# A change to a kernel

A Trainium2 kernel in raw Bass. Each change is traced through the code before it is run; then its result is given, and at the end why.

## The inputs

From the reference program:

~~~python
kernel_name = 'mk_conv_preact_d4_conv_nchw384_d9e6d1'
~~~

The reference program's inputs, by name, type and shape:

~~~text
x: float32 [8, 384, 32, 32]
L0_conv_w_qkv: float32 [1152, 384]
L0_conv_w_proj: float32 [384, 384]
L0_conv_b_proj: float32 [384]
L1_conv_ln1_g: float32 [384]
L1_conv_ln1_b: float32 [384]
L1_conv_Lambda: float32 [192, 2]
L1_conv_Bmat: float32 [192, 384, 2]
L1_conv_Cmat: float32 [384, 192, 2]
L1_conv_D: float32 [384]
L1_conv_log_step: float32 [192]
L1_conv_ln2_g: float32 [384]
L1_conv_ln2_b: float32 [384]
L1_conv_W_enc: float32 [768, 384]
L1_conv_W_dec: float32 [384, 384]
L2_conv_w77: float32 [384, 1, 7, 7]
L2_conv_b77: float32 [384]
L2_conv_w53: float32 [384, 1, 5, 3]
L2_conv_b53: float32 [384]
L2_conv_w35: float32 [384, 1, 3, 5]
L2_conv_b35: float32 [384]
L2_conv_w7w: float32 [384, 1, 1, 7]
L2_conv_w7h: float32 [384, 1, 7, 1]
L2_conv_w5w: float32 [384, 1, 1, 5]
L2_conv_w5h: float32 [384, 1, 5, 1]
L3_conv_Wk: float32 [384, 384]
L3_conv_Wv: float32 [384, 384]
L3_conv_Wr: float32 [384, 384]
L3_conv_Wo: float32 [384, 384]
L3_conv_ln_g: float32 [384]
L3_conv_ln_b: float32 [384]
L3_conv_w_param: float32 [384]
L3_conv_u: float32 [384]
L3_conv_conv_w: float32 [384, 384, 3, 3]
L3_conv_bn_g: float32 [384]
L3_conv_bn_b: float32 [384]
L3_conv_gamma_g: float32 [1, 384, 1, 1]
L3_conv_gamma_s: float32 [1, 384, 1, 1]
~~~

## The kernel

This version passes the check below. Parts that the changes do not touch are left out, as marked.

~~~python
from contextlib import ExitStack
import numpy as np
import concourse.bass as bass
from concourse import mybir
F32 = mybir.dt.float32
F32R = mybir.dt.float32r
ALU = mybir.AluOpType
ACT = mybir.ActivationFunctionType
AX = mybir.AxisListType
P = 128
HALF = 512
BANKS = 8
# ... lines 13 to 15 left out
    def __init__(self, sem, per=None, head=0):
        self.sem, self.per, self.head, self.count = sem, per, head, 0
    def next(self):
        self.count += 1
        return self.sem
# ... lines 21 to 23 left out
    def at(self, nth, i=None):
        assert self.per is None or nth <= self.per
        if i is None:
            return nth
        assert nth + self.head >= 1
        return i * self.per + nth + self.head
# ... lines 30 to 61 left out
        self.both = sb(name + "_both", [P, 2], F32)
# ... lines 63 to 75 left out
        nc, both = self.nc, self.both
# ... lines 77 to 100 left out
HEAD = 48
HEADS = 8
B, C, T = 8, 384, 1024
CT = C // P
def attention_layer(nc, const, x_in, x_out, w_qkv, w_proj, b_proj):
# ... lines 106 to 108 left out
    N = HEADS * UNITS
    RING, SLOTS, LAG = 4, 4, 2
# ... lines 111 to 113 left out
    PIECES = 4 * CT
    LATE = 2
    EARLY = PIECES - LATE
    PIECE_AT = {}
    for n in range(PIECES):
        head, part = ((0, n) if n < LATE else (3 + (n - LATE) // 2, (n - LATE) % 2))
# ... lines 120 to 122 left out
    AHEAD, BEHIND = 2, 2
# ... lines 124 to 130 left out
    with ExitStack() as ctx:
        def sb(name, shape, dt=F32):
            return ctx.enter_context(nc.sbuf_tensor(name, shape, dt))
        def signal(name, per=None, head=0):
            return Signal(ctx.enter_context(nc.semaphore(name)), per, head)
# ... lines 136 to 163 left out
        m_psum = ctx.enter_context(nc.psum_tensor("m_psum", [P, 4, HALF], F32))
# ... lines 165 to 199 left out
        TURNS = [(t, name) for t in range(CT) for name in ("k", "q", "v")] + [(pair, "proj") for pair in range(PAIRS)]
# ... lines 201 to 390 left out
        def _(dve):
# ... lines 392 to 421 left out
            def row_max(g, tile, i):
# ... lines 423 to 425 left out
                source = pair_of(other_pair(g, tile, i)).rearrange("p a b -> p (a b)")
                nc.vector.tensor_reduce(maxima[:, g % 2, tile:tile + 1], source,
                                        AX.X, ALU.max, negate=True).then_inc(rows_max.next(), 1)
            def low_values(tile, i):
                dve.wait_ge(v_kept.sem, v_kept.at(tile + 1, i))
                source = m_psum[:, 2 + tile % 2, 0:C].rearrange("p (h d) -> p h d", d=HEAD)
                nc.vector.tensor_tensor(v[:, tile, :, 64:64 + HEAD], source, as_f32(v[:, tile, :, 0:HEAD]),
                                        ALU.subtract).then_inc(v_low.next(), 1)
# ... lines 434 to 456 left out
            for n, (t, name) in enumerate(TURNS[:SPLITS]):
                high, low = weights[name]
                dve.wait_ge(high_kept.sem, high_kept.at(n + 1))
                nc.vector.tensor_tensor(low[:, t, :], BANKS_OF[n % BANKS], as_f32(high[:, t, :]), ALU.subtract).then_inc(low_kept.next(), 1)
# ... lines 461 to 469 left out
            def batch_pass(i, last):
                for h in range(HEADS):
                    for n in range(UNITS):
# ... lines 473 to 498 left out
                        if at in VECTOR_LOWS:
                            u = h * UNITS + n
                            dve.wait_ge(exped.sem, exped.at(u + 1, i))
                            nc.vector.tensor_tensor(probs_lo[:, u % RING, :], probs[:, u % RING, :], as_f32(probs_hi[:, u % RING, :]),
                                                    ALU.subtract).then_inc(vector_low.next(), 1)
# ... lines 504 to 525 left out
        def _(pe):
            pe.sem_inc(*weighed.lead())
            def turn(n):
                part, name = TURNS[n]
# ... lines 530 to 536 left out
                for m in range(CT):
                    if name == "proj":
                        source = proj_rows[:, m, 2 * part:2 * part + 2, :].rearrange("p a b -> p (a b)")
                    else:
                        source = qkv_rows[:, CT * ("q", "k", "v").index(name) + m, part::CT]
# ... lines 542 to 575 left out
            def row_scores(g, tile, i):
                if tile == 0:
                    pe.wait_ge(head_loaded[g % 2], head_total(g, i, 80))
                place, other = (g - AHEAD, tile), other_pair(g, tile, i)
# ... lines 580 to 634 left out
            pe.wait_ge(qk_low.sem, qk_low.at(EARLY))
# ... lines 636 to 640 left out
            def batch_pass(i, last):
# ... lines 642 to 661 left out
                else:
                    pe.wait_ge(qk_low.sem, qk_low.at(piece(EARLY - 1, 1, i), i))
# ... lines 664 to 691 left out
class ChannelNorm:
# ... lines 693 to 701 left out
    def tensor_mean(self, psum, summed, half):
        return self.nc.tensor.matmul(psum[:, half, :], self.col_mean, summed[:, half * HALF:(half + 1) * HALF], start=True, stop=True)
    def over_tiles(self, ap):
        return ap.unsqueeze(1).broadcast_to([P, CT, HALF])
    def vector_centre(self, x, half):
        cols = x[:, :, half * HALF:(half + 1) * HALF]
        return self.nc.vector.tensor_tensor(cols, cols, self.over_tiles(self.mean_psum[:, half, :]), ALU.subtract)
    def scalar_square(self, squares, x, half):
        cols = slice(half * HALF, (half + 1) * HALF)
# ... lines 711 to 713 left out
    def scalar_exp(self, half):
        return self.nc.scalar.activation(self.inv[:, half, :], self.inv[:, half, :], ACT.Exp, scale=-0.5)
    def vector_scale(self, x, half):
# ... lines 717 to 723 stand in the diff
    TURN = 6.283185
    TO_ONE = 12582912.0
    TO_HIGH = 1536.0
    RING = 4
    with ExitStack() as ctx:
        def sb(name, shape, dt=F32):
            return ctx.enter_context(nc.sbuf_tensor(name, shape, dt))
        def signal(name, per=None, head=0):
            return Signal(ctx.enter_context(nc.semaphore(name)), per, head)
        b_w = sb("b_w", [P, CT, TILES, P])
        c_w = sb("c_w", [P, TILES, C])
        enc_w = sb("enc_w", [P, CT, 2 * C])
        dec_w = sb("dec_w", [P, CT, C])
        rows = {n: sb(n + "_c", [P, CT]) for n in ("ln1_g", "ln1_b", "ln2_g", "ln2_b", "D")}
        tables = sb("tables", [P, 2, J, T])
        decay = sb("decay", [P, J])
# ... lines 740 to 742 left out
        xres = sb("xres1", [P, CT, T])
        f1 = [sb(f"f1_{n}", [P, CT, T]) for n in range(2)]
# ... lines 745 to 751 stand in the diff
        out_stats = sb("out_stats", [P, 6, 6])
        psum = ctx.enter_context(nc.psum_tensor("psum1", [P, RING, HALF], F32))
# ... lines 754 to 757 left out
        def flat(tile, first, count):
            whole = tile[:, :, :].rearrange("p t n -> p (t n)")
            return whole[:, first:first + count]
# ... lines 761 to 767 stand in the diff
        count, times, high, low, whole = u[:, 0, :].bitcast(mybir.dt.int32), u[:, 1, :], u[:, 2, :], u[:, 3, :], z[:, 0, :]
        lam = sb("lam", [P, J, 2])
# ... lines 770 to 775 stand in the diff
        with nc.cleanup_on_exit(), ExitStack() as setup:
            lam_loaded, b_loaded, c_loaded, w_loaded, params = (nc.alloc_semaphore(n) for n in (
# ... lines 778 to 784 stand in the diff
            block = setup.enter_context(nc.Block())
            @block.sync
            def _(sp):
# ... lines 788 to 796 left out
                sp.dma_start(c_rows, w["Cmat"].rearrange("(p m) s e -> p m (s e)", m=CT)).then_inc(c_loaded, 16)
# ... lines 798 to 801 left out
                sp.wait_ge(x_loaded, 16)
            @block.gpsimd
# ... lines 804 to 813 stand in the diff
                act.wait_ge(lam_loaded, 16 * 2 * len(places))
                nc.scalar.activation(stride, log_step[:, :], ACT.Exp).then_inc(s.next(), 1)
                act.wait_ge(v.sem, v.at(1))
                nc.scalar.activation(r, a, ACT.Exp).then_inc(s.next(), 1)
                act.wait_ge(v.sem, v.at(SMALL))
                nc.scalar.activation(trig[:, :, :], trig[:, :, :], ACT.Sin, scale=TURN).then_inc(s.next(), 1)
                for n in range(CT * 3 + TILES + CT):
                    act.wait_ge(turned.sem, turned.at(n + 1))
                    source = psum[:, n % RING, 0:C]
                    if n < CT * 3:
                        t, which = n // 3, n % 3
                        target = dec_w[:, t, :] if which == 2 else enc_w[:, t, which * C:(which + 1) * C]
                        nc.scalar.copy(target, source).then_inc(kept.next(), 1)
                    elif n < CT * 3 + TILES:
                        if n == CT * 3:
                            act.wait_ge(v.sem, v.at(GAINS))
                        k = n - CT * 3
# ... lines 831 to 837 stand in the diff
                def do(ins):
                    ins.then_inc(v.next(), 1)
                    dve.wait_ge(v.sem, v.at(v.count))
                V.memset(eps[:, :], LN_EPS)
                dve.wait_ge(s.sem, s.at(1))
                do(V.tensor_tensor(a, re, stride, ALU.mult))
                do(V.tensor_tensor(f, im, stride, ALU.mult))
                do(V.tensor_scalar(f, f, 1.0 / (2.0 * np.pi), None, ALU.mult))
                do(V.tensor_scalar(trig[:, 0, :], f, 0.25, None, ALU.add))
                V.tensor_scalar(s2, f, TO_ONE, TO_ONE, ALU.add, ALU.subtract).then_inc(v.next(), 1)
                do(V.tensor_scalar(s1, trig[:, 0, :], TO_ONE, TO_ONE, ALU.add, ALU.subtract))
                do(V.tensor_tensor(trig[:, 0, :], trig[:, 0, :], s1, ALU.subtract))
                V.tensor_scalar(f_high, f, TO_HIGH, TO_HIGH, ALU.add, ALU.subtract).then_inc(v.next(), 1)
                do(V.tensor_tensor(trig[:, 1, :], f, s2, ALU.subtract))
                assert v.count == SMALL
                do(V.tensor_tensor(f_low, f, f_high, ALU.subtract))
                do(V.tensor_tensor(s1, f, f, ALU.mult))
                do(V.tensor_scalar(keep[:, 0:1], s1[:, 0:1], 0.0625, 2.0, ALU.is_lt, ALU.mult))
# ... lines 856 to 862 stand in the diff
                do(V.reciprocal(size, size))
# ... lines 864 to 868 left out
                do(V.tensor_tensor(s1, nr, re, ALU.mult))
                do(V.tensor_tensor(s2, ni, im, ALU.mult))
                do(V.tensor_tensor(s1, s1, s2, ALU.add))
                do(V.tensor_tensor(gain[:, 0, :], s1, size, ALU.mult))
                do(V.tensor_tensor(s1, ni, re, ALU.mult))
                do(V.tensor_tensor(s2, nr, im, ALU.mult))
                do(V.tensor_tensor(s1, s1, s2, ALU.subtract))
                do(V.tensor_tensor(gain[:, 1, :], s1, size, ALU.mult))
# ... lines 877 to 888 stand in the diff
                                                   ALU.mult, sign).then_inc(bar.next(), 1)
                    dve.wait_ge(bar.sem, bar.at(bar.count))
            @block.tensor
            def _(pe):
                pe.wait_ge(w_loaded, 16 * 3)
                for n in range(CT * 3 + TILES + CT):
                    if n >= RING:
                        pe.wait_ge(kept.sem, kept.at(n - RING + 1))
                    if n < CT * 3:
                        t, which = n // 3, n % 3
                        sources = [(dec_rows if which == 2 else enc_rows[:, which])[:, m, t::CT] for m in range(CT)]
                    elif n < CT * 3 + TILES:
                        k = n - CT * 3
# ... lines 902 to 918 stand in the diff
            "gn_moments", "gn_groups", "gn_var", "gn_rstd", "gn_shift"))
# ... lines 920 to 924 left out
        summed_x1, summed_sq1, summed_x2, summed_sq2 = (signal(n, 4) for n in ("summed_x1", "summed_sq1", "summed_x2", "summed_sq2"))
# ... lines 926 to 932 stand in the diff
        y_product = signal("y_product", 2 * CT)
# ... lines 934 to 939 left out
        res_added = signal("res_added", 2)
# ... lines 941 to 947 stand in the diff
        for i in range(-1, B):
            if i + 1 < B:
                ORDER += [("b", i + 1, n) for n in range(2 * TILES)]
            if i >= 1:
                ORDER += [("dec", i - 1, n) for n in range(EARLY, 2 * CT)]
            if i >= 0:
                ORDER += [("enc", i, n) for n in range(4 * CT)] + [("dec", i, n) for n in range(early(i))]
# ... lines 955 to 961 stand in the diff
            return slice(half * HALF, (half + 1) * HALF)
        def batch(i):
            return 0 <= i < B
        block = ctx.enter_context(nc.Block())
        @block.sync
        def _(sp):
            def store(i):
                sp.wait_ge(out_made.sem, out_made.at(2 * CT, i))
                sp.dma_start(x_out[i:i + 1].rearrange("a (p t) n -> p (a t n)", t=CT), xres[:, :, :].rearrange("p t n -> p (t n)")).then_inc(stored, 16)
            for i in range(-3, B):
                if i == 0:
                    sp.dma_start(xres[:, :, :].rearrange("p t n -> p (t n)"), x_in[0:1].rearrange("a (p t) n -> p (a t n)", t=CT)).then_inc(res_loaded, 16)
                if batch(i + 3) and i + 3 > 0:
                    sp.wait_ge(xin_free.sem, xin_free.at(i + 3))
                    sp.dma_start(xin[:, :], x_in[i + 3:i + 4].rearrange("a (p t) n -> p (a t n)", t=CT)).then_inc(x_loaded, 16)
                if i >= 1:
# ... lines 978 to 980 left out
                    sp.dma_start(xres[:, :, :].rearrange("p t n -> p (t n)"), x_in[i:i + 1].rearrange("a (p t) n -> p (a t n)", t=CT)).then_inc(res_loaded, 16)
# ... lines 982 to 1002 left out
        def _(act):
            def group_norm(i):
# ... lines 1005 to 1009 left out
                for t in range(CT):
                    nc.scalar.activation(f1[i % 2][:, t, :], xin[:, t * T:(t + 1) * T], ACT.Identity,
                                         scale=gn.rstd[:, :], bias=gn.shift[:, :]).then_inc(normed.next(), 1)
                act.wait_ge(normed.sem, normed.at(CT, i))
                act.sem_inc(xin_free.next(), 1)
            def squares(norm, target, source, centred, squared, i):
                for half in range(2):
                    act.wait_ge(centred.sem, centred.at(half + 1, i))
                    norm.scalar_square(target, source, half).then_inc(squared.next(), 1)
# ... lines 1019 to 1025 left out
            def affine(at, g, b, scaled, made, i):
                for half in range(2):
                    act.wait_ge(scaled.sem, scaled.at(half + 1, i))
# ... lines 1029 to 1034 stand in the diff
                    if n >= 2:
                        act.wait_ge(hid_made.sem, hid_made.at(n - 1, i))
                    nc.scalar.activation(gate[:, n % 2, :], bank("enc", i, 2 * n), ACT.Gelu).then_inc(gated.next(), 1)
            for i in range(-2, B):
                if batch(i) or batch(i + 2):
                    nc.scalar.preload_act_table_set("natural_log_exp_and_others")
                if batch(i + 2):
# ... lines 1042 to 1051 stand in the diff
                if batch(i):
                    gates(i, 0, 2)
                if batch(i + 2):
                    affine(f1[i % 2], rows["ln1_g"], rows["ln1_b"], scaled1, f1_made, i + 2)
# ... lines 1056 to 1064 stand in the diff
                        at = y[:, n % CT, cols(n // CT)]
                        nc.scalar.activation(at, at, ACT.Gelu).then_inc(y_gelu.next(), 1)
        @block.vector
        def _(dve):
# ... lines 1069 to 1081 left out
            def scale(norm, at, inv_made, scaled, i):
# ... lines 1083 to 1085 left out
            def table(j):
                V = nc.vector
                def do(ins):
                    ins.then_inc(table_step.next(), 1)
                    dve.wait_ge(table_step.sem, table_step.now())
# ... lines 1091 to 1093 left out
                do(V.tensor_scalar(whole, high, TO_ONE, TO_ONE, ALU.add, ALU.subtract))
                do(V.tensor_tensor(high, high, whole, ALU.subtract))
                do(V.scalar_tensor_tensor(high, times, f_low[:, j:j + 1], high, ALU.mult, ALU.add))
                for n, quarter in enumerate((0.25, 0.0)):
                    do(V.tensor_scalar(low, high, quarter, None, ALU.add))
                    do(V.tensor_scalar(whole, low, TO_ONE, TO_ONE, ALU.add, ALU.subtract))
                    last = V.tensor_tensor(tables[:, n, j, :], low, whole, ALU.subtract)
                    if n == 0:
                        do(last)
# ... lines 1103 to 1109 stand in the diff
                base = TURNS_IN * half
                if half == 1:
                    dve.wait_ge(turned_in.sem, turned_in.at(base, i))
# ... lines 1113 to 1131 stand in the diff
                nc.vector.tensor_tensor(to[2], to[2], more[2], ALU.add).then_inc(turned_in.next(), 1)
            def scan(i, k):
                dve.wait_ge(turned_in.sem, turned_in.at(2 * TURNS_IN, i))
                nc.vector.tensor_tensor_scan(z[:, k, :], decay[:, k // 2:k // 2 + 1].broadcast_to([P, T]), u[:, k, :], 0.0,
                                             ALU.mult, ALU.add).then_inc(scanned.next(), 1)
            def turn_out(i, n):
                cos, sin = ([tables[:, m, j, :] for j in range(J)] for m in range(2))
                if n == 0:
                    dve.wait_ge(scanned.sem, scanned.at(CT, i))
                if n == 4:
# ... lines 1142 to 1147 stand in the diff
                                  (prod[:, 1, :], z[:, 0, :], sin[0], ALU.mult),
# ... lines 1149 to 1155 stand in the diff
                dve.wait_ge(gated.sem, gated.at(n + 1, i))
                dve.wait_ge(hidden.sem, hidden.at(2 * n + 2, i))
                nc.vector.tensor_tensor(hid[:, m, cols(half)], gate[:, n % 2, :], bank("enc", i, 2 * n + 1), ALU.mult).then_inc(hid_made.next(), 1)
            def add_residual(i, half):
                dve.wait_ge(res_loaded, 16 * (i + 1))
                dve.wait_ge(f_made.sem, f_made.at(CT * (half + 1), i))
                nc.vector.tensor_tensor(xres[:, :, cols(half)], xres[:, :, cols(half)], y[:, :, cols(half)], ALU.add).then_inc(res_added.next(), 1)
            def outputs(i, first, end):
                for n in range(first, end + 1):
                    if n < end:
# ... lines 1166 to 1168 left out
                        nc.vector.tensor_tensor(xres[:, m, cols(half)], xres[:, m, cols(half)], bank("dec", i, n), ALU.add).then_inc(out_made.next(), 1)
                    if n > first:
                        last = n - 1
                        dve.wait_ge(out_made.sem, out_made.at(n, i))
                        nc.vector.bn_stats(out_stats[:, last, :], xres[:, last % CT, cols(last // CT)]).then_inc(step.next(), 1)
# ... lines 1174 to 1190 left out
            def activations(i):
                for n in range(2 * CT + 2):
                    if n < 2 * CT:
                        m, half = n % CT, n // CT
                        dve.wait_ge(y_product.sem, y_product.at(n + 1, i))
                        nc.vector.scalar_tensor_tensor(y[:, m, cols(half)], f1[i % 2][:, m, cols(half)], rows["D"][:, m:m + 1],
                                                       bank("c", i, n), ALU.mult, ALU.add).then_inc(y_plain.next(), 1)
# ... lines 1198 to 1204 left out
            for i in range(-3, B):
                here, after, third = batch(i), batch(i + 1), batch(i + 2)
# ... lines 1207 to 1255 left out
                if after:
                    activations(i + 1)
        @block.tensor
        def _(pe):
            def wait_for_bank(kind, i, n):
                place = PLACE[kind, i, n]
                if place < RING:
                    return
# ... lines 1264 to 1269 stand in the diff
                    pe.wait_ge(out_made.sem, out_made.at(m + 1, j))
                else:
# ... lines 1272 to 1277 left out
            def fill_b(i, half, first, last):
                pe.wait_ge(f1_made.sem, f1_made.at(CT * (half + 1), i))
                for k in range(first, last):
                    n = TILES * half + k
                    wait_for_bank("b", i, n)
                    for t in range(CT):
                        ins = nc.tensor.matmul(bank("b", i, n), b_w[:, t, k, :], f1[i % 2][:, t, cols(half)],
                                               start=(t == 0), stop=(t == CT - 1))
                    ins.then_inc(u_product.next(), 1)
# ... lines 1287 to 1307 left out
            def fill_c(i):
                pe.wait_ge(turned_out.sem, turned_out.at(TURNS_OUT, i))
                for n in range(2 * CT):
                    m, half = n % CT, n // CT
                    wait_for_bank("c", i, n)
                    for k in range(TILES):
                        ins = nc.tensor.matmul(bank("c", i, n), c_w[:, k, m * P:(m + 1) * P], u[:, k, cols(half)],
                                               start=(k == 0), stop=(k == TILES - 1))
                    ins.then_inc(y_product.next(), 1)
            def sums(norm, psum_at, summed, made, signal_to, i):
                for half in range(2):
                    pe.wait_ge(made.sem, made.at(2 * half + 2, i))
                    norm.tensor_mean(psum_at, summed, half).then_inc(signal_to.next(), 1)
            for i in range(-2, B):
                here, after, third = batch(i), batch(i + 1), batch(i + 2)
                if third:
                    groups(i + 2)
                if after:
                    fill_b(i + 1, 0, 0, 2)
                if here:
# ... lines 1328 to 1342 stand in the diff
                    sums(norm1, norm_psums[0], first_sums[:, 0, :], summed_sq1, varied1, i + 2)
                if here:
                    fill_enc(i)
                    fill_dec(i, 0, early(i))
                if after:
                    fill_c(i + 1)
class LastWeights:
# ... lines 1350 to 1352 left out
    def __init__(self, nc, ctx, w):
        def sb(name, shape):
            return ctx.enter_context(nc.sbuf_tensor(name, shape, F32))
# ... lines 1356 to 1362 left out
        self.cols = {n: sb(n + "_3", [P, CT]) for n in self.VECTORS}
# ... lines 1364 to 1375 left out
        V, cols = self.nc.vector, self.cols
# ... lines 1377 to 1380 left out
def depthwise_layer(nc, const, x_in, x_out, both, w, last):
    S = 32
    TAPS = 7
    LEAD = S - 1 - TAPS // 2
    ROW = LEAD + TAPS
    GROUP = 8
# ... lines 1387 to 1389 left out
    READ = WINDOW - (ROW - S)
    N = B * S
    RING = 4
    with nc.cleanup_on_exit(), ExitStack() as ctx:
        def sb(name, shape, dt=F32):
            return ctx.enter_context(nc.sbuf_tensor(name, shape, dt))
        def signal(name):
            return Signal(nc.alloc_semaphore(name))
        moments = sb("moments2", [P, B, 2])
        var, rstd, shift = (sb(n + "2", [P, B]) for n in ("var", "rstd", "shift"))
        CHANNELS = P * TAPS * ROW
        padded_dram = nc.dram_tensor("padded_dram", [CT * CHANNELS + LEAD], F32).ap()
# ... lines 1402 to 1414 left out
        psum = ctx.enter_context(nc.psum_tensor("psum2", [P, BANKS, 2, N], F32))
# ... lines 1416 to 1432 left out
        set_up, normed, turned, convolved, kept, back = (
# ... lines 1434 to 1468 left out
        def _(pool):
# ... lines 1470 to 1474 left out
            for n in last.VECTORS:
                source = last.w[n] if len(last.w[n].shape) == 1 else last.w[n].rearrange("a c b d -> (a c b d)")
                pool.dma_start(last.cols[n][:, :], source.rearrange("(p t) -> p t", t=CT)).then_inc(vectors_loaded, 16)
# ... lines 1478 to 1480 left out
            def load_bands(n):
# ... lines 1482 to 1486 left out
                for q in range(QUADS):
                    target = bands[q * S:(q + 1) * S, g, :, :, :].rearrange("p a b c -> p (a b c)")[:, 0:READ]
                    source = bass.AP(tensor=padded_dram.tensor, offset=padded_dram.offset + t * CHANNELS + (q * S + g * GROUP) * TAPS * ROW,
                                     ap=[[1, S], [1, READ]])
                    pool.dma_start(target, source).then_inc(band_loaded[n % 2], 16)
# ... lines 1492 to 1516 left out
        def _(act):
            conv_source = last.w["conv_w"].rearrange("(p m) c a b -> p m (c a b)", m=CT)
            def normalise(s):
# ... lines 1520 to 1523 left out
                nc.scalar.activation(xn[:, s % 2, :], xin[s % RING], ACT.Identity,
                                     scale=rstd[:, b:b + 1], bias=shift[:, b:b + 1]).then_inc(normed.next(), 1)
            def keep(t, g):
# ... lines 1527 to 1530 left out
                for q in range(QUADS):
                    at = q * GROUP + 2 * g
                    nc.scalar.copy(yt[t % 2][:, at:at + 2, :, :].rearrange("p c b h -> p (c b h)"),
                                   psum[:, n % 2 * QUADS + q, :, :].rearrange("p c n -> p (c n)")).then_inc(kept.next(), 1)
# ... lines 1535 to 1538 left out
            nc.scalar.activation(rstd[:, :], rstd[:, :], ACT.Exp, scale=-0.5).then_inc(rstd_made.next(), 1)
# ... lines 1540 to 1562 left out
            for n, (_, target) in enumerate(weight_pieces):
                act.wait_ge(weight_turned.sem, weight_turned.at(n + 1))
                source = psum[:, n % 4, :, :].rearrange("p c n -> p (c n)")[:, 0:C]
                nc.scalar.copy(target, source).then_inc(weight_kept.next(), 1)
        @block.vector
        def _(dve):
# ... lines 1569 to 1577 left out
            def turn_back(k):
                t, b = k // B, k % B
                if b == 0:
                    dve.wait_ge(kept.sem, GROUPS_T * QUADS * (t + 1))
# ... lines 1582 to 1590 left out
            V.tensor_copy(moments[:, :, :].rearrange("p b e -> p (b e)"), psum[:, BANKS - 1, 0, 0:2 * B]).then_inc(set_up.next(), 1)
# ... lines 1592 to 1594 left out
            V.scalar_tensor_tensor(var[:, :], moments[:, :, 1], GN_EPS, var[:, :], ALU.add, ALU.subtract).then_inc(var_made.next(), 1)
# ... lines 1596 to 1631 left out
        def _(pe):
# ... lines 1633 to 1654 left out
            for n, (blocks, _) in enumerate(weight_pieces):
# ... lines 1656 to 1661 left out
                for j, source in enumerate(blocks):
                    bank = psum[:, n % 4, :, :].rearrange("p c n -> p (c n)")
                    ins = nc.tensor.transpose(bank[:, j * P:(j + 1) * P], source, const["ident"])
                ins.then_inc(weight_turned.next(), 1)
def rwkv_layer(nc, const, x_in, x_out, last):
    S, LN_EPS, NEG = 32, 1e-5, -1e38
    SLOTS, BANK = 3, 6
    with ExitStack() as ctx:
        def sb(name, shape, dt=F32):
            return ctx.enter_context(nc.sbuf_tensor(name, shape, dt))
        def signal(name, per=None, head=0):
            return Signal(ctx.enter_context(nc.semaphore(name)), per, head)
        lin_w, conv_w, cols = last.lin_w, last.conv_w, last.cols
# ... lines 1675 to 1679 left out
        xres = sb("xres3", [P, CT, T])
# ... lines 1681 to 1691 left out
        gates = [(to_e[:, 0, 0:HALF]), (to_e[:, 0, HALF:T]), (to_f[:, 0, 1:1 + HALF]), (to_f[:, 0, 1 + HALF:1 + T]),
                 (to_a[:, 0, 0:HALF]), (to_a[:, 0, HALF:T])]
        psum = ctx.enter_context(nc.psum_tensor("psum3", [P, BANK, HALF], F32))
# ... lines 1695 to 1699 left out
        RING = run("kv", 0, 6) + run("conv", 0, 1) + run("kv", 6, 10) + run("conv", 1, 2) + run("kv", 10, 12) + run("conv", 2, 7) + \
            run("gate", 0, 2 * CT) + run("conv", 7, 4 * CT)
        FACTOR = (1, 2, 0, 3)
# ... lines 1703 to 1738 left out
        mixed = signal("mixed", 2 * CT)
# ... lines 1740 to 1781 left out
        def _(act):
# ... lines 1783 to 1800 left out
            with act.Fori(0, B) as i:
# ... lines 1802 to 1807 left out
                def keep_conv(m):
# ... lines 1809 to 1812 left out
                    source = psum[:, (at - 1) % BANK, :].rearrange("p (a b) -> p a b", a=2)
                    nc.scalar.activation(side_columns(0), source, ACT.Identity, scale=bn_scale[:, m:m + 1], bias=cols["bn_b"][:, m:m + 1])
                    nc.scalar.activation(side_columns(1), source, ACT.Identity,
                                         scale=bn_scale[:, m:m + 1], bias=cols["bn_b"][:, m:m + 1]).then_inc(emptied.next(), 1)
# ... lines 1817 to 1887 left out
        def _(dve):
            g0, g1, g2, minus = conv_w[:, :, :, 0, :], conv_w[:, :, :, 1, :], conv_w[:, :, :, 3, :], conv_w[:, :, :, 2, :]
# ... lines 1890 to 1904 left out
            def mix(n, i):
                one, other, op = ((0, 2, ALU.subtract), (1, 2, ALU.add), (2, 1, ALU.subtract), (3, 1, ALU.subtract))[FACTOR[n]]
# ... lines 1907 to 1919 left out
            with dve.Fori(0, B) as i:
# ... lines 1921 to 1980 left out
                def sum_side(m, n):
                    at = filled_at("conv", 4 * m + n)
                    source = psum[:, (at - 1) % BANK, :].rearrange("p (a b) -> p a b", a=2)
# ... lines 1984 to 1991 left out
                    if n != 2:
                        if n == 3:
                            dve.wait_ge(side_summed.sem, side_summed.at(4 * m + 3, i))
                        scale = bn_minus if n == 1 else bn_scale
# ... lines 1996 to 2083 left out
        def _(pe):
# ... lines 2085 to 2089 left out
            with pe.Fori(0, B) as i:
                def fill(at):
# ... lines 2092 to 2098 left out
                    bank = psum[:, at % BANK, :]
                    if kind == "conv":
                        m, factor = n // 4, FACTOR[n % 4]
# ... lines 2102 to 2161 left out
        last = LastWeights(nc, ctx, {k[8:]: v for k, v in args.items() if k.startswith("L3_conv_")})
# ... lines 2163 to 2178 left out
~~~

## The check

Each version is built for the chip and then run in the instruction-level simulator with its race detector on. The run must end, and the outputs must be finite and agree with the reference within bounds. A version can fail by a data race, a semaphore race, a deadlock, NaN or inf, wrong values, a read of memory that it has not written, or a refusal by the build. The simulator fills memory that was never written with NaN and refuses most reads of bytes that still belong to an earlier tile.

## Change 1, to the kernel above

~~~diff
--- before.py
+++ after.py
@@ -717,7 +717,7 @@
         cols = x[:, :, half * HALF:(half + 1) * HALF]
         return self.nc.vector.tensor_tensor(cols, cols, self.over_tiles(self.inv[:, half, :]), ALU.mult)
 def s5_layer(nc, const, x_in, x_out, moments_out, w):
-    TILES, J = 4, 2
+    TILES, J = 3, 2
     STATES = w["log_step"].shape[0]
     REST = STATES - P
     LN_EPS = 1e-5
@@ -745,7 +745,7 @@
         y = sb("y1", [P, CT, T])
         hid = sb("hid1", [P, CT, T])
         first_sums = sb("first_sums", [P, CT, T])
-        u = sb("u1", [P, TILES, T])
+        u = sb("u1", [P, TILES + 1, T])
         z = sb("z1", [P, CT, T])
         prod = sb("prod1", [P, 2, T])
         gate = sb("gate1", [P, 2, HALF])
@@ -761,7 +761,7 @@
         enc_rows = flat(hid, 0, 2 * CT * C).rearrange("p (h m c) -> p h m c", h=2, m=CT)
         dec_rows = flat(xres, 0, CT * C).rearrange("p (m c) -> p m c", m=CT)
         c_rows = flat(xres, CT * C, CT * 2 * STATES).rearrange("p (m s) -> p m s", m=CT)
-        c_mix = flat(xres, CT * C + CT * 2 * STATES, CT * 2 * P).rearrange("p (m k s) -> p m k s", m=CT, k=2)
+        c_mix = flat(xres, CT * C + CT * 2 * STATES, CT * P).rearrange("p (m s) -> p m s", m=CT)
         b_rows = flat(y, 0, J * C * 2).rearrange("p (j c e) -> p j c e", j=J, e=2)
         b_part = flat(y, J * C * 2, C)
         b_bar = flat(f1[0], 0, TILES * C).rearrange("p (k c) -> p k c", k=TILES)
@@ -770,6 +770,7 @@
         log_step = sb("log_step", [P, J])
         gain = sb("gain", [P, 2, J])
         keep = sb("keep", [P, TILES])
+        swapped = u[:, 3, :]
         stride, a, f, f_high, f_low, r, s1, s2, nr, ni, size = (sb("s5_" + n, [P, J])[:, :] for n in (
             "step", "a", "f", "fh", "fl", "r", "s1", "s2", "nr", "ni", "size"))
         trig = sb("s5_trig", [P, 2, J])
@@ -778,7 +779,7 @@
                 "lam_loaded", "b_loaded", "c_loaded", "w_loaded", "params"))
             counted, v, s, mixed, bar, turned, kept = (Signal(nc.alloc_semaphore(n)) for n in (
                 "counted", "s5_v", "s5_s", "c_mixed", "b_barred", "turned1", "kept1"))
-            SMALL, GAINS = 9, 9 + 24
+            SMALL, GAINS = 9, 9 + 23
             places = ((0, P, 0), (0, REST, 1), (64, 64 + REST, 1))
             def states_of(j):
                 return slice(j * P, min(STATES, (j + 1) * P))
@@ -804,10 +805,9 @@
             def _(pool):
                 pool.iota(count, pattern=[[1, T]], base=0, channel_multiplier=0).then_inc(counted.next(), 1)
                 pool.wait_ge(c_loaded, 16)
-                for k in range(2):
-                    for part in range(2):
-                        source = c_rows[:, :, 2 * P + (part + k) % 2:2 * STATES:2]
-                        pool.tensor_copy(c_mix[:, :, k, part * REST:(part + 1) * REST], source).then_inc(mixed.next(), 1)
+                for part in range(2):
+                    source = c_rows[:, :, 2 * P + part:2 * STATES:2]
+                    pool.tensor_copy(c_mix[:, :, part * REST:(part + 1) * REST], source).then_inc(mixed.next(), 1)
             @block.scalar
             def _(act):
                 nc.scalar.preload_act_table_set("natural_log_exp_and_others")
@@ -831,7 +831,7 @@
                         nc.scalar.activation(c_w[:, k, :], source, ACT.Copy, scale=keep[:, k:k + 1]).then_inc(kept.next(), 1)
                     else:
                         t = n - CT * 3 - TILES
-                        nc.scalar.copy(b_w[:, t, :, :].rearrange("p k q -> p (k q)"), psum[:, n % RING, :]).then_inc(kept.next(), 1)
+                        nc.scalar.copy(b_w[:, t, :, :].rearrange("p k q -> p (k q)"), psum[:, n % RING, 0:TILES * P]).then_inc(kept.next(), 1)
             @block.vector
             def _(dve):
                 V, re, im = nc.vector, lam[:, :, 0], lam[:, :, 1]
@@ -856,7 +856,6 @@
                 do(V.tensor_scalar(keep[:, 1:2], s1[:, 0:1], 0.0625, -2.0, ALU.is_lt, ALU.mult))
                 do(V.tensor_scalar(keep[0:64, 2:3], s1[0:64, 1:2], 0.0625, 2.0, ALU.is_lt, ALU.mult))
                 do(V.tensor_scalar(keep[64:P, 2:3], s1[64:P, 1:2], 0.0625, -2.0, ALU.is_lt, ALU.mult))
-                do(V.tensor_scalar(keep[:, 3:4], s1[:, 1:2], 0.0625, -2.0, ALU.is_lt, ALU.mult))
                 do(V.tensor_tensor(s1, re, re, ALU.mult))
                 do(V.tensor_tensor(s2, im, im, ALU.mult))
                 do(V.tensor_tensor(size, s1, s2, ALU.add))
@@ -877,12 +876,10 @@
                 do(V.tensor_copy(s2, s1))
                 assert v.count == GAINS
                 dve.wait_ge(b_loaded, 16 * len(places))
-                for k, (first, last), j, minus in ((0, (0, P), 0, 0), (1, (0, P), 0, 1), (2, (0, 64), 1, 0), (2, (64, P), 1, 1),
-                                                   (3, (0, 64), 1, 1), (3, (64, P), 1, 2)):
+                for k, (first, last), j, part in ((0, (0, P), 0, 0), (1, (0, P), 0, 1), (2, (0, 64), 1, 0), (2, (64, P), 1, 1)):
                     b_re, b_im = b_rows[first:last, j, :, 0], b_rows[first:last, j, :, 1]
                     g_re, g_im = gain[first:last, 0, j:j + 1], gain[first:last, 1, j:j + 1]
-                    one, its, other, whose, sign = ((b_im, g_im, b_re, g_re, ALU.subtract), (b_re, g_im, b_im, g_re, ALU.add),
-                                                    (b_re, g_re, b_im, g_im, ALU.subtract))[minus]
+                    one, its, other, whose, sign = ((b_im, g_im, b_re, g_re, ALU.subtract), (b_re, g_im, b_im, g_re, ALU.add))[part]
                     nc.vector.tensor_scalar(b_part[first:last, :], one, its, None, ALU.mult).then_inc(bar.next(), 1)
                     dve.wait_ge(bar.sem, bar.at(bar.count))
                     nc.vector.scalar_tensor_tensor(b_bar[first:last, k, :], other, whose, b_part[first:last, :],
@@ -902,17 +899,17 @@
                         if k == 0:
                             pe.wait_ge(c_loaded, 16)
                         if k == 2:
-                            pe.wait_ge(mixed.sem, mixed.at(4))
-                        sources = [c_rows[:, m, k:2 * P:2] if k < 2 else c_mix[:, m, k - 2, :] for m in range(CT)]
+                            pe.wait_ge(mixed.sem, mixed.at(2))
+                        sources = [c_rows[:, m, k:2 * P:2] if k < 2 else c_mix[:, m, :] for m in range(CT)]
                     else:
                         if n == CT * 3 + TILES:
-                            pe.wait_ge(bar.sem, bar.at(12))
+                            pe.wait_ge(bar.sem, bar.at(8))
                         sources = [b_bar[:, k, n - CT * 3 - TILES::CT] for k in range(TILES)]
                     for m, source in enumerate(sources):
                         ins = nc.tensor.transpose(psum[:, n % RING, m * P:(m + 1) * P], source, const["ident"])
                     ins.then_inc(turned.next(), 1)
         xin_free = signal("xin_free1")
-        table_step, table_made, table_bent = signal("table_step"), signal("table_made", J), signal("table_bent", J)
+        table_step, table_made, table_bent = signal("table_step"), signal("table_made", J), signal("table_bent", J + 2)
         step = signal("step1")
         act_step = signal("act_step1")
         gn_moments, gn_groups, gn_var, gn_rstd, gn_shift = (signal(n + "1", 1) for n in (
@@ -926,7 +923,8 @@
         f1_made = signal("f1_made", 2 * CT)
         f_made = signal("f_made", 2 * CT)
         u_product = signal("u_product", 2 * TILES)
-        TURNS_IN, TURNS_OUT = 9, 8
+        TURNS_IN, TURNS_OUT = 9, 9
+        swapped_in, swapped_out = signal("swapped_in", 4), signal("swapped_out", 2)
         turned_in = signal("turned_in", 2 * TURNS_IN)
         scanned = signal("scanned", CT)
         turned_out = signal("turned_out", TURNS_OUT)
@@ -941,7 +939,7 @@
         decoded = signal("decoded", 2 * CT)
         out_made = signal("out_made", 2 * CT)
         out_measured = signal("out_measured", 1)
-        EARLY = 4
+        EARLY = CT
         def early(i):
             return EARLY if i + 1 < B else 2 * CT
         ORDER = []
@@ -955,7 +953,7 @@
             if i + 1 < B:
                 ORDER += [("c", i + 1, n) for n in range(2 * CT)]
         PLACE = {item: n for n, item in enumerate(ORDER)}
-        LAST_READ = (4, 3, 6, 7)
+        LAST_READ = (4, 3, 5)
         def bank(kind, i, n):
             return psum[:, PLACE[kind, i, n] % RING, :]
         def cols(half):
@@ -1029,6 +1027,17 @@
                     for t in range(CT):
                         nc.scalar.activation(at[:, t, cols(half)], at[:, t, cols(half)], ACT.Identity,
                                              scale=g[:, t:t + 1], bias=b[:, t:t + 1]).then_inc(made.next(), 1)
+            def swap(source, half, made):
+                for part in range(2):
+                    nc.scalar.copy(swapped[part * 64:(part + 1) * 64, half], source[64 - part * 64:P - part * 64]).then_inc(made.next(), 1)
+            def swap_in(i, half):
+                if half == 0 and i > 0:
+                    act.wait_ge(turned_out.sem, turned_out.at(TURNS_OUT, i - 1))
+                act.wait_ge(u_product.sem, u_product.at(TILES * half + 3, i))
+                swap(bank("b", i, TILES * half + 2), cols(half), swapped_in)
+            def swap_out(i):
+                act.wait_ge(scanned.sem, scanned.at(3, i))
+                swap(z[:, 2, :], slice(0, T), swapped_out)
             def gates(i, first, last):
                 for n in range(first, last):
                     act.wait_ge(hidden.sem, hidden.at(2 * n + 1, i))
@@ -1042,10 +1051,15 @@
                     group_norm(i + 2)
                 if batch(i):
                     squares(norm2, z, y, centred2, squared2, i)
+                if batch(i + 1):
+                    swap_in(i + 1, 0)
                 if batch(i + 2):
                     squares(norm1, first_sums, f1[i % 2], centred1, squared1, i + 2)
                 if batch(i):
                     inverses(norm2, varied2, inv_made2, i)
+                if batch(i + 1):
+                    swap_in(i + 1, 1)
+                if batch(i):
                     affine(y, rows["ln2_g"], rows["ln2_b"], scaled2, f_made, i)
                 if batch(i + 2):
                     inverses(norm1, varied1, inv_made1, i + 2)
@@ -1056,9 +1070,16 @@
                 if i == -2:
                     for j in range(J):
                         act.wait_ge(table_made.sem, table_made.at(j + 1))
-                        nc.scalar.activation(tables[:, :, j, :], tables[:, :, j, :], ACT.Sin, scale=TURN).then_inc(table_bent.next(), 1)
+                        whole_or_signed = ((tables[:, :, 0, :], TURN),) if j == 0 else (
+                            (tables[:, 0, 1, :], TURN), (tables[0:64, 1, 1, :], TURN), (tables[64:P, 1, 1, :], -TURN))
+                        for angles, factor in whole_or_signed:
+                            nc.scalar.activation(angles, angles, ACT.Sin, scale=factor).then_inc(table_bent.next(), 1)
                 if batch(i):
-                    gates(i, 2, 2 * CT)
+                    gates(i, 2, 3)
+                if batch(i + 1):
+                    swap_out(i + 1)
+                if batch(i):
+                    gates(i, 3, 2 * CT)
                 if batch(i + 1):
                     for n in range(2 * CT):
                         act.wait_ge(y_plain.sem, y_plain.at(n + 1, i + 1))
@@ -1103,7 +1124,7 @@
                 last.then_inc(table_made.next(), 1)
                 dve.wait_ge(table_made.sem, table_made.at(j + 1))
             def turn_in(i, half, between=None):
-                re, im, one, other = (bank("b", i, TILES * half + k) for k in range(TILES))
+                re, im, rest = (bank("b", i, TILES * half + k) for k in range(TILES))
                 cos, sin = ([tables[:, n, j, cols(half)] for j in range(J)] for n in range(2))
                 to = [u[:, k, cols(half)] for k in range(CT)]
                 more = [prod[:, 0, 0:HALF], prod[:, 0, HALF:T], prod[:, 1, 0:HALF]]
@@ -1113,19 +1134,20 @@
                 elif i > 0:
                     dve.wait_ge(turned_out.sem, turned_out.at(TURNS_OUT, i - 1))
                 else:
-                    dve.wait_ge(table_bent.sem, table_bent.at(J))
+                    dve.wait_ge(table_bent.sem, table_bent.at(J + 2))
                 dve.wait_ge(u_product.sem, u_product.at(TILES * half + 2, i))
                 nc.vector.tensor_tensor(to[0], re, cos[0], ALU.mult).then_inc(turned_in.next(), 1)
                 nc.vector.tensor_tensor(more[0], im, sin[0], ALU.mult).then_inc(turned_in.next(), 1)
                 nc.vector.tensor_tensor(to[1], im, cos[0], ALU.mult).then_inc(turned_in.next(), 1)
                 nc.vector.tensor_tensor(more[1], re, sin[0], ALU.mult).then_inc(turned_in.next(), 1)
+                dve.wait_ge(u_product.sem, u_product.at(TILES * half + 3, i))
+                nc.vector.tensor_tensor(to[2], rest, cos[1], ALU.mult).then_inc(turned_in.next(), 1)
                 dve.wait_ge(turned_in.sem, turned_in.at(base + 2, i))
                 nc.vector.tensor_tensor(to[0], to[0], more[0], ALU.add).then_inc(turned_in.next(), 1)
                 if between is not None:
                     between()
-                dve.wait_ge(u_product.sem, u_product.at(TILES * half + 4, i))
-                nc.vector.tensor_tensor(to[2], one, cos[1], ALU.mult).then_inc(turned_in.next(), 1)
-                nc.vector.tensor_tensor(more[2], other, sin[1], ALU.mult).then_inc(turned_in.next(), 1)
+                dve.wait_ge(swapped_in.sem, swapped_in.at(2 * half + 2, i))
+                nc.vector.tensor_tensor(more[2], swapped[:, cols(half)], sin[1], ALU.mult).then_inc(turned_in.next(), 1)
                 dve.wait_ge(turned_in.sem, turned_in.at(base + 4, i))
                 nc.vector.tensor_tensor(to[1], to[1], more[1], ALU.subtract).then_inc(turned_in.next(), 1)
                 dve.wait_ge(turned_in.sem, turned_in.at(base + 7, i))
@@ -1142,6 +1164,10 @@
                     dve.wait_ge(turned_out.sem, turned_out.at(2, i))
                 if n == 6:
                     dve.wait_ge(turned_out.sem, turned_out.at(4, i))
+                if n == 7:
+                    dve.wait_ge(swapped_out.sem, swapped_out.at(2, i))
+                if n == 8:
+                    dve.wait_ge(turned_out.sem, turned_out.at(8, i))
                 to, x0, x1, op = ((u[:, 0, :], z[:, 0, :], cos[0], ALU.mult),
                                   (prod[:, 0, :], z[:, 1, :], sin[0], ALU.mult),
                                   (u[:, 1, :], z[:, 1, :], cos[0], ALU.mult),
@@ -1149,7 +1175,8 @@
                                   (u[:, 0, :], u[:, 0, :], prod[:, 0, :], ALU.subtract),
                                   (u[:, 2, :], z[:, 2, :], cos[1], ALU.mult),
                                   (u[:, 1, :], u[:, 1, :], prod[:, 1, :], ALU.add),
-                                  (u[:, 3, :], z[:, 2, :], sin[1], ALU.mult))[n]
+                                  (swapped, swapped, sin[1], ALU.mult),
+                                  (u[:, 2, :], u[:, 2, :], swapped, ALU.subtract))[n]
                 nc.vector.tensor_tensor(to, x0, x1, op).then_inc(turned_out.next(), 1)
             def apply_gate(i, n):
                 m, half = n % CT, n // CT
@@ -1264,6 +1291,8 @@
                 old, j, m = ORDER[place - RING]
                 if old == "b":
                     pe.wait_ge(turned_in.sem, turned_in.at(TURNS_IN * (m // TILES) + LAST_READ[m % TILES], j))
+                    if m % TILES == 2:
+                        pe.wait_ge(swapped_in.sem, swapped_in.at(2 * (m // TILES) + 2, j))
                 elif old == "enc":
                     pe.wait_ge((gated, hid_made)[m % 2].sem, (gated, hid_made)[m % 2].at(m // 2 + 1, j))
                 elif old == "dec":
@@ -1328,15 +1357,13 @@
                     sums(norm2, norm_psums[1], z[:, 0, :], summed_x2, averaged2, i)
                 if after:
                     fill_b(i + 1, 0, 2, TILES)
-                    fill_b(i + 1, 1, 0, 1)
+                    fill_b(i + 1, 1, 0, 2)
                 if third:
                     sums(norm1, norm_psums[0], first_sums[:, 0, :], summed_x1, averaged1, i + 2)
                 if after:
-                    fill_b(i + 1, 1, 1, 2)
+                    fill_b(i + 1, 1, 2, TILES)
                 if here:
                     sums(norm2, norm_psums[1], z[:, 0, :], summed_sq2, varied2, i)
-                if after:
-                    fill_b(i + 1, 1, 2, TILES)
                 if batch(i - 1):
                     fill_dec(i - 1, EARLY, 2 * CT)
                 if third:
~~~

### Trace

1. The diff, in order.
- TILES goes from 4 to 3. `u` keeps 4 rows, `b_w`, `c_w` and `keep` shrink, and `c_mix` becomes [P, CT, P].
- `swapped = u[:, 3, :]` is new. GAINS drops from 33 to 32.
- Pool makes 2 mixed copies instead of 4. The `b_w` copy reads `0:TILES * P`. One `keep` write goes.
- The `b_bar` loop has 4 entries. PE waits `mixed` 2 and `bar` 8.
- `table_bent` is J+2 per round. TURNS_OUT is 9. `swapped_in` (4) and `swapped_out` (2) are new. EARLY is 3 and LAST_READ is (4, 3, 5).
- ACT gains `swap_in` and `swap_out`, and the Sin for j=1 is split in three.
- `turn_in`, `turn_out`, `wait_for_bank` and the PE fill order change.

2. Setup counts. One `do` is removed, so 33−1=32 meets `assert v.count == GAINS`. Pool increments `mixed` twice, and PE waits 2. The `b_bar` loop has 4 trips of 2 increments, so `bar` reaches 8, as PE waits. `c_mix` begins at 1152+3·2·STATES. The partition split at 64 gives REST 64 and STATES 192, so it ends at 1152+1152+384=2688 of 3072. `b_bar` takes 3·384=1152 of 3072. The PSUM copy reads 384 columns, written by three transposes of 128. These agree.

3. Signs of the mixed tile. Partitions 0:64 hold re and 64:128 hold im. Sin for j=1 is +sin on top and −sin below. `turn_in` gives re·cos+im·sin on top and im·cos−re·sin below. `turn_out` subtracts, giving re·cos−im·sin and im·cos+re·sin. `keep[:, 2]` is 2 above and −2 below, and the `c_mix` columns are re then im in the same order. The arithmetic holds.

4. Table Sin. The three activations for j=1 plus one for j=0 give 4, equal to `table_bent.at(J + 2)`. The centred turn times ±TURN stays in ±π. Is `u[:, 3, :]`, the table's `low`, still live when `swap_in(0, 0)` writes it? ACT waits `table_made.at(2)` at i=-2, and the last read of `low` precedes that increment. The swap runs at i=-1, so the earlier use is finished.

5. Numbering in `turn_in`: 1 to0, 2 more0, 3 to1, 4 more1, 5 to2, 6 to0 add, 7 more2, 8 to1 subtract, 9 to2 add. The waits at base+2, base+4 and base+7 cover their operands. The re bank is last read at op 4, im at op 3, rest at op 5, matching LAST_READ. The bank of `rest` is also read by ACT, and the added `swapped_in.at(2 * (m // TILES) + 2)` guards its refill by PE.

6. Lifetime of `swapped`. `swap_in(i, 0)` waits `turned_out` 9 of i−1, after the DVE subtract read it. DVE reads each half after `swapped_in` 2 or 4. `swap_out` waits `scanned` 3, which follows `turned_in` 18, so both halves are consumed. `turn_out` n=7 waits `swapped_out` 2 and n=8 waits `turned_out` 8, which also covers `u[:, 2, :]` from n=5. PE's `fill_c` now reads only `u[:, 0..2]`. `z[:, 2, :]` is next overwritten after DVE has passed n=7. No SBUF race follows.

7. Operand legality. ACT reads and writes PSUM and SBUF. The swap moves partitions 64..127 to 0..63 through dim 0 with starts at 0 and 64, one PSUM input. `swapped * sin` has two SBUF inputs both starting at partition 0. Nothing here calls for a refusal.

8. Bank order. With RING 4, b0..b3 follow the previous c2..c5. b4 waits b0 (turned_in 4) and b5 waits b1 (turned_in 3). The residual dec(i−1,3) follows b2, needing turned_in 5 and swapped_in 2. The PE issue order b0,b1 / b2 / b3,b4 / b5 / dec matches ORDER. No cycle among these: b4 and b5 need only the first four DVE ops of half 0.

9. Could ACT's position deadlock? `swap_in(i+1, 0)` comes after `squares(norm2)` and `swap_in(i+1, 1)` after `inverses(norm2)`, which needs PE's `summed_sq2` matmul, issued after b5. DVE half 1 waits `swapped_in` 4. Whether DVE makes its norm2 steps before that wait lies in lines 1207 to 1255, left out. Likewise the calls of `turn_out` up to n=8. The printed lines show no cycle.

10. Now the bank of `rest`, n=2 at half 0. DVE: `dve.wait_ge(u_product.sem, u_product.at(TILES * half + 3, i))`, then `tensor_tensor(to[2], rest, cos[1], ALU.mult)`. ACT: `act.wait_ge(u_product.sem, u_product.at(TILES * half + 3, i))`, then two `nc.scalar.copy` from `bank("b", i, TILES * half + 2)`. Both are released by the same value, 3 at i=0. Does anything order DVE op 5 against the copies? DVE waits `swapped_in` only before op 7, two ops later. ACT waits nothing from op 5; its extra wait is on the previous batch's `turned_out`. So the pair is unordered, in all four quadrants of one bank.

11. Both accesses are reads. Does that excuse them? The Trainium skill's PSUM page says two different engines on the same bank and quadrant at one time collide, ScalarE read against VectorE read included, with wrong data returned. It also says the hardware does not arbitrate. The copies cover 64 partitions each and 512 columns, and DVE covers all 128, so both copies overlap op 5's region. Half 1 repeats this with value 6. Elsewhere, as in `low_values`, a DVE read of a bank is held behind ACT's `v_kept`; here no such wait stands before op 5.

12. Weighing. The arithmetic, counts, slot lifetimes and bank refills close. A deadlock through the left-out DVE order is possible but unshown. The fault that the printed lines do show is the unordered pair of PSUM reads by ACT and DVE on the bank of `rest`, in every batch. Whether the race detector counts two reads as a conflict is the doubt left. The forecast is a PSUM bank conflict at the first `turn_in`.

Verdict before the run: it fails with a data race (chance of passing: 40 in 100).

### Result

The version failed with a data race.

~~~text
PsumBankConflict: PSUM bank conflict (core 0): Activation READ(psum1) and the earlier DVE READ(psum1) both use PSUM bank 2, partitions 64-95, and nothing orders them: the earlier instruction is DVE instruction #1392 and engine Activation is only synchronized with DVE instructions through #1387.
Prior Instruction I-8401 : DVE TensorTensor wait:S[u_product]>=3 out=[dt.float32@u1_set+2048:[[4096, 128], [1, 512]]] in=[dt.float32@psum1_set+1024:[[2048, 128], [1, 512]], dt.float32@tables_set+1024:[[4096, 128], [1, 512]]] op=AluOpType.mult  update:S[turned_in]++1
Current Instruction I-7637 : ACT TensorCopy wait:S[u_product]>=3 out=[dt.float32@u1_set+3072:[[4096, 64], [1, 512]]] in=[dt.float32@psum1_set+132096:[[2048, 64], [1, 512]]]  update:S[swapped_in]++1
  Fi
~~~

## Trying a fix

Steps 10 and 11 found it. Prior: DVE op 5 reads `rest`, PSUM bank 2, and updates `turned_in`. Current: the ACT copy to partitions 0:64 reads the same bank from partition 64. Both wait `u_product` 3. DVE #1392 is unordered for ACT; the message is cut at "Fi".

~~~diff
--- before.py
+++ after.py
@@ -1035,4 +1035,5 @@
                     act.wait_ge(turned_out.sem, turned_out.at(TURNS_OUT, i - 1))
                 act.wait_ge(u_product.sem, u_product.at(TILES * half + 3, i))
+                act.wait_ge(turned_in.sem, turned_in.at(TURNS_IN * half + 5, i))
                 swap(bank("b", i, TILES * half + 2), cols(half), swapped_in)
             def swap_out(i):
~~~

ACT now copies `rest` only after DVE op 5, at `turned_in` 5 or 14 of each batch's 18, so both halves are ordered. DVE needs `swapped_in` only before op 7, which closes no cycle by itself. The new risk is a deadlock, if left-out DVE lines before op 5 wait for ACT work placed after `swap_in`. A fault in the left-out calls of `turn_out` could also show now. A pass is more likely than not. Chance of passing: 72 in 100.

The patched version passed the check.

The pass confirms that ordering DVE op 5 before both ACT copies ends the conflict in both halves, and that the wait closes no cycle with the left-out DVE lines that the forecast guessed at; the patched version was not run on a chip. It cures the fault and keeps the whole change. Waiting for `swapped_in` before op 5 would be the other place.

## Why change 1 failed

The deciding rule is in the Trainium skill's PSUM page: two engines that access one bank and quadrant at once collide, even when both only read. An order between each reader and PE does not order the readers against each other. Before the change `one` and `other` were separate banks, and the printed lines have only DVE reading them. On a chip an overlap in time can give wrong data and status 1004.

The trace in hindsight. The forecast was right. Steps 10 and 11 decided it and hold. The result settles the doubt in step 12: the detector does count two reads by different engines as a conflict. The cycle asked about in step 9 rested on left-out lines; the failing run stopped before it could show one, and the patched version, which makes ACT wait more, ran to its end. Step 6's claim about the next overwrite of `z[:, 2, :]` quotes no line; the patched version's run reported no race there.

To carry over. When a change gives a PSUM bank a second reading engine, check that waits, direct or through a chain, order the two readers against each other, not only each reader against the producer or the refill; unordered reads of one bank and quadrant by two engines conflict too.
